# A change to a kernel

A Trainium2 kernel in raw Bass. Each change is traced through the code before it is run; then its result is given, and at the end why.

## The inputs

From the reference program:

~~~python
kernel_name = 'mk_gps_d1_gnn_r8_7035f7'
~~~

The reference program's inputs, by name, type and shape:

~~~text
x: float32 [6250, 256]
src: int32 [100000]
dst: int32 [100000]
edge_type_8: int32 [100000]
L0_gnn_bases: float32 [2, 30, 256, 256]
L0_gnn_coeffs: float32 [2, 8, 30]
L0_gnn_self_loops: float32 [2, 256, 256]
L0_mix_wq: float32 [256, 256]
L0_mix_bq: float32 [256]
L0_mix_wk: float32 [256, 256]
L0_mix_bk: float32 [256]
L0_mix_wv: float32 [256, 256]
L0_mix_bv: float32 [256]
L0_mix_wo: float32 [256, 256]
L0_mix_bo: float32 [256]
L0_ffn_router_w: float32 [32, 256]
L0_ffn_router_b: float32 [32]
L0_ffn_W1: float32 [32, 256, 64]
L0_ffn_b1: float32 [32, 64]
L0_ffn_W2: float32 [32, 64, 256]
L0_ffn_b2: float32 [32, 256]
~~~

## The kernel

This version passes the check below. Parts that the changes do not touch are left out, as marked.

~~~python
from contextlib import ExitStack
import numpy as np
import concourse.bass as bass
from concourse import mybir
F32 = mybir.dt.float32
F32R = mybir.dt.float32r
BF16 = mybir.dt.bfloat16
I32 = mybir.dt.int32
ALU = mybir.AluOpType
ACT = mybir.ActivationFunctionType
AX = mybir.AxisListType
ds = bass.ds
P = 128
N, D = 6250, 256
NB = -(-N // P)
NP = NB * P
LAST = N - (NB - 1) * P
H2 = D // P
NE = 100000
NT = -(-NE // P)
R = 8
# ... lines 22 to 24 left out
NTP = NG * TPG
RG = 16
FREE = 2
HALF = 2
ROW = D + 4
SKIP = 1 << 20
XS, XG = 16, 4
WARM = 116
HD = 32
E, HID = 32, 64
MAXT = (NP + E * (P - 1)) // P
EPS = 1e-5
PAD_DST = 8 * N
assert MAXT % XS == 0
# ... lines 39 to 44 stand in the diff
    def sb(self, name, shape, dt=F32):
        return self.ctx.enter_context(self.nc.sbuf_tensor(f"{self.tag}_{name}", shape, dt))
    def ps(self, name, shape, dt=F32):
# ... lines 48 to 58 stand in the diff
        self.xT = s.sb("xT", [P, H2, NP])
        self.dst = s.sb("dst", [P, NTP])
        self.idx = s.sb("idx", [P, NTP], I32)
        self.bound = s.sb("bound", [1, P], I32)
        self.reuse = s.sb("reuse", [1, NG - RG], I32)
        self.iota = s.sb("iota", [P, P])
        self.ident = s.sb("ident", [P, P])
        self.zero = s.sb("zero", [P, P], BF16)
        self.blockno = s.sb("blockno", [P, NB + 1])
        self.dinv = s.sb("dinv", [P, NB])
        self.kvn = s.sb("kvn", [P, H2, P + P // HD])
        self.dve_own, self.scattered = s.sem("dve_own"), s.sem("scattered")
        self.agg_sems = {n: s.sem(n) for n in ("groups_in", "gate", "ring_ok", "agg_ok", "agg_free",
                                               *(f"oh_ok{h}" for h in range(HALF)), *(f"oh_free{h}" for h in range(HALF)))}
# ... lines 73 to 80 left out
def load_weights(eng, g, wr, l, sem, lo=0, hi=D // 4):
    for q in range(4):
        at, p = (l * 4 + q) * R, q % 2 * (P // 2)
        eng.dma_start(wr[p + lo:p + hi, q // 2, :].rearrange("p (r o) -> p r o", r=R),
                      by_input(g.wrel[at:at + R, :])[lo:hi, :, :]).then_inc(sem, 16)
WEIGHTS_IN = 16 * 4
def table_rows(g, l, b):
    return g.table[l][ds(b * (P * R), P * R), :].rearrange("(p r) d -> p (r d)", r=R)
def startup(nc, g, a):
# ... lines 90 to 99 left out
    with ExitStack() as ctx:
# ... lines 101 to 108 left out
        before = s.sb("before", [P, NG - 1])
# ... lines 110 to 121 left out
        rows = s.sb("rows", [P, 2, R * D])
# ... lines 123 to 128 left out
        x_in = [s.sem(f"x_in{c}") for c in range(NCH)]
        x_pad, io, const_ok, e_in = (s.sem(n) for n in ("x_pad", "io", "const_ok", "e_in"))
        var_ok, std_ok, xn_ok, xT_ps, xT_ok = (s.sem(n) for n in ("var_ok", "std_ok", "xn_ok", "xT_ps", "xT_ok"))
        bi_ok, bi_out, bound_in = (s.sem(n) for n in ("bi_ok", "bi_out", "bound_in"))
        cf_zero, cf_in, w_ps, w_sb = (s.sem(n) for n in ("cf_zero", "cf_in", "w_ps", "w_sb"))
        wr_in = [s.sem(f"wr_in{k}") for k in range(2)]
        bs_in = [s.sem(f"bs_in{k}") for k in range(BUF)]
        w_out = [s.sem(f"w_out{k}") for k in range(2)]
        whigh_ok, wlow_ok, high_ok, low_ok, chunk_ok, chunk_free = (s.sem(n) for n in (
            "whigh_ok", "wlow_ok", "high_ok", "low_ok", "chunk_ok", "chunk_free"))
        stored = [s.sem(f"stored{k}") for k in range(2)]
        dve_own = g.dve_own
# ... lines 141 to 145 left out
        def _(eng):
# ... lines 147 to 163 left out
            for j in range(2):
                for k in range(2):
                    eng.wait_ge(w_out[k], 16 * (j + 1) * NPC // 4)
                load_weights(eng, g, rows, 0, wr_in[j], j * D // 8, (j + 1) * D // 8)
# ... lines 168 to 173 left out
            eng.dma_start(xs[0:LAST, NB - 1, :], a["x"][(NB - 1) * P:N, :]).then_inc(x_in[NCH - 1], 16)
# ... lines 175 to 177 left out
        def _(eng):
# ... lines 179 to 184 left out
            eng.iota(uio[:, :], [[1, NG - RG]], base=2, channel_multiplier=0).then_inc(io, 1)
            eng.wait_ge(xT_ps, G)
            eng.dma_start(dsti[:, :], a["dst"]).then_inc(e_in, 16)
            eng.dma_start(eti[:, :], a["edge_type_8"]).then_inc(e_in, 16)
            eng.dma_start(srci[:, :], a["src"]).then_inc(e_in, 16)
            eng.dma_start(dl[:, :], a["dst"][P - 1:P, :].to_broadcast([P, NTP])).then_inc(e_in, 16)
            eng.wait_ge(bi_ok, 1)
            eng.dma_start(g.bounds.rearrange("(p c) -> p c", c=1), bi[:, :]).then_inc(bi_out, 16)
            eng.wait_ge(bi_out, 16)
            eng.dma_start(g.bound[:, :], g.bounds.rearrange("(a w) -> a w", a=1)).then_inc(bound_in, 16)
            eng.wait_ge(bound_in, 16)
        @block.vector
        def _(eng):
# ... lines 198 to 204 stand in the diff
                    ins = V.bn_stats(st[:, j, :], xs[:, c * G + j, :])
                seq(ins)
                for j in range(G):
                    ins = V.bn_aggr(mv[:, c % 2, j, :], st[:, j, :])
                ins.then_inc(var_ok, 1)
            def norm(c):
                eng.wait_ge(std_ok, c + 1)
                seq(V.reciprocal(sd[:, c % 2, 1, :], sd[:, c % 2, 0, :]))
                for j in range(G):
                    ins = V.tensor_scalar(xs[:, c * G + j, :], xs[:, c * G + j, :], mv[:, c % 2, j, 0:1],
                                          sd[:, c % 2, 1, j:j + 1], ALU.subtract, ALU.mult)
                ins.then_inc(xn_ok, 1)
            def low_part(b):
                eng.wait_ge(high_ok, b + 1)
                if b >= 2:
                    eng.wait_ge(chunk_ok, NC * (b - 1))
                V.tensor_tensor(low[:, b % 2, :, :], g.xT[:, :, b * P:(b + 1) * P], high[:, b % 2, :, :],
                                ALU.subtract).then_inc(low_ok, 1)
# ... lines 223 to 243 left out
            for n, (lo, hi) in enumerate(CH):
                eng.wait_ge(whigh_ok, n + 1)
                V.tensor_tensor(wlow[:, :, lo:hi], rows[:, :, lo:hi], whigh[:, :, lo:hi], ALU.subtract).then_inc(wlow_ok, 1)
# ... lines 247 to 256 left out
        def _(eng):
            def turn(b):
                if b % G == 0:
                    eng.wait_ge(xn_ok, b // G + 1)
                if b >= 4 and b % 2 == 0:
                    eng.wait_ge(xT_ok, b // 2 - 1)
                for h in range(H2):
                    mm = nc.tensor.transpose(pT[:, b % 4, h * P:(h + 1) * P], xs[:, b, h * P:(h + 1) * P],
                                             g.ident[:, :])
                if b % 2 or b == NB - 1:
                    mm.then_inc(xT_ps, 1)
# ... lines 268 to 275 left out
            def multiply(b):
                eng.wait_ge(low_ok, b + 1)
                x, w = (high[:, b % 2, :, :], low[:, b % 2, :, :]), (whigh, wlow)
                for n, (lo, hi) in enumerate(CH):
                    if b == 0:
                        eng.wait_ge(wlow_ok, n + 1)
                    else:
                        eng.wait_ge(chunk_free, NC * (b - 1) + n + 1)
                    for h in range(H2):
                        for i, j in ((0, 0), (0, 1), (1, 0)):
                            mm = nc.tensor.matmul(psum[:, n, 0:hi - lo], x[i][:, h, :], w[j][:, h, lo:hi],
                                                  start=(h == i + j == 0), stop=(h == H2 - 1 and i == 1))
                    mm.then_inc(chunk_ok, 1)
# ... lines 289 to 301 left out
        def _(eng):
# ... lines 303 to 305 left out
            def turned(b):
                n = min(2, NB - b)
                eng.wait_ge(xT_ps, b // 2 + 1)
                nc.scalar.copy(g.xT[:, :, b * P:(b + n) * P].rearrange("p h (k n) -> p k h n", k=n),
                               pT[:, b % 4:b % 4 + n, :].rearrange("p k (h n) -> p k h n", h=H2)).then_inc(xT_ok, 1)
            def weights(n):
                if n >= 2:
                    eng.wait_ge(w_out[n % 2], 16 * (n // 2))
                for q in range(4):
                    i = 4 * n + q
                    eng.wait_ge(w_ps, i + 1)
                    nc.scalar.copy(wst[:, n % 2, q * 512:(q + 1) * 512], psum[0:4 * R, 6 + i % 2, :]).then_inc(w_sb, 1)
# ... lines 318 to 320 left out
            def high_part(b):
                eng.wait_ge(xT_ok, b // 2 + 1)
                nc.scalar.copy(high[:, b % 2, :, :], g.xT[:, :, b * P:(b + 1) * P]).then_inc(high_ok, 1)
            def store(b):
                if b >= 2:
                    eng.wait_ge(stored[b % 2], 16 * (b // 2))
                for n, (lo, hi) in enumerate(CH):
                    eng.wait_ge(chunk_ok, NC * b + n + 1)
                    nc.scalar.copy(rows[:, b % 2, lo:hi], psum[:, n, 0:hi - lo]).then_inc(chunk_free, 1)
                eng.wait_ge(chunk_free, NC * (b + 1))
                eng.dma_start(table_rows(g, 0, b), rows[:, b % 2, :]).then_inc(stored[b % 2], 16)
# ... lines 332 to 345 left out
            for lo, hi in CH:
                nc.scalar.copy(whigh[:, :, lo:hi], rows[:, :, lo:hi]).then_inc(whigh_ok, 1)
# ... lines 348 to 358 left out
            for k in range(2):
                eng.wait_ge(stored[k], 16 * ((NB + 1 - k) // 2))
                eng.wait_ge(w_out[k], 16 * NW // 2)
class Aggregate:
    def __init__(self, nc, s, g, l):
        self.nc, self.g, self.l = nc, g, l
        self.width = D + 1 if l == 0 else D
        self.ring = s.sb("ring", [P, RG, TPG, ROW])
# ... lines 367 to 370 left out
        self.pairs = s.sem("pairs")
        self.groups_in, self.gate, self.ring_ok = sems["groups_in"], sems["gate"], sems["ring_ok"]
        self.landed = [s.sem(f"landed{j}") for j in range(RG)]
        self.agg_ok, self.agg_free = sems["agg_ok"], sems["agg_free"]
        self.oh_ok = [sems[f"oh_ok{h}"] for h in range(HALF)]
        self.oh_free = [sems[f"oh_free{h}"] for h in range(HALF)]
    def groups_of(self, eng, b):
        return (eng.value_load(self.g.bound[0:1, ds(b, 1)], min_val=0, max_val=NG - 1),
                eng.value_load(self.g.bound[0:1, ds(b + 1, 1)], min_val=0, max_val=NG - 1))
    def count(self, eng, between=None):
        for q in range(NG):
            eng.wait_ge(self.landed[q % RG], 16 * sum(min(TPG, NT - p * TPG) for p in range(q % RG, q + 1, RG)))
            eng.sem_inc(self.groups_in, 1)
            if between:
                between(q)
    def gather(self, eng):
        for q in range(NG):
            if q >= RG and q % FREE == 0:
                last = eng.value_load(self.g.reuse[0:1, q + FREE - 1 - RG:q + FREE - RG], min_val=2, max_val=NG + NB)
                eng.wait_ge(self.pairs, last)
                eng.sem_inc(self.gate, 1)
            for t in range(min(TPG, NT - q * TPG)):
                at = q * TPG + t
                eng.indirect_dma_start(self.ring[:, q % RG, t, 0:D], None, self.g.table[self.l][:, :],
# ... lines 395 to 409 stand in the diff
        n = TPG // HALF
        q0, q1 = self.groups_of(eng, b)
        seq(self.nc.vector.tensor_scalar(self.col[:, :], self.g.iota[:, :], self.g.blockno[:, ds(b, 1)], None, ALU.add))
        with eng.Fori(q0, q1 + 1) as q:
            for h in range(HALF):
                take(eng, self.oh_free[h])
                self.nc.vector.tensor_tensor(self.oh[:, h, :, :], self.col[:, :].unsqueeze(1).to_broadcast([P, n, P]),
                                             self.g.dst[:, ds(q * TPG + h * n, n)].unsqueeze(2).to_broadcast([P, n, P]),
                                             ALU.is_equal).then_inc(self.oh_ok[h], 1)
# ... lines 419 to 425 stand in the diff
            for h in range(HALF):
                take(eng, self.oh_ok[h])
                for i in range(n):
                    t = h * n + i
                    mm = nc.tensor.matmul(pagg[:, k, 0:self.width], self.oh[:, h, i, :],
                                          self.ring[:, ds(q & (RG - 1), 1), t, 0:self.width].rearrange("p o n -> p (o n)"),
                                          start=False, stop=False, skip_group_check=True)
                    if t == 0:
                        mm.then_inc(self.pairs, 1)
                    elif i == n - 1:
                        mm.then_inc(self.oh_free[h], 1)
        nc.tensor.matmul(pagg[:, k, 0:2], g.zero[:, :], g.zero[:, 0:2], start=False, stop=True,
                         skip_group_check=True).then_inc(self.agg_ok, 1)
def gnn_first(nc, g, a):
    W = 2
    CW = R * D // (2 * W)
    with ExitStack() as ctx:
        s = Scope(nc, ctx, "gnn0")
        agg = Aggregate(nc, s, g, 0)
        rows = s.sb("rows", [P, 2, R * D])
        whigh = s.sb("whigh", [P, H2, R * D], F32R)
        wlow = s.sb("wlow", [P, H2, R * D], F32R)
        high = s.sb("high", [P, H2, P], F32R)
        low = s.sb("low", [P, H2, P], F32R)
        ws = s.sb("ws", [P, H2, D])
        own = s.sb("own", [P, D])
        x1T = s.sb("x1T", [P, 2, H2, P])
        xn = s.sb("xn", [P, D])
# ... lines 454 to 460 stand in the diff
        kf = s.sb("kf", [P, 2, D])
        vb = s.sb("vb", [P, 2, H2, P + 2])
        mask = s.sb("mask", [P, P])
        ksum = s.sb("ksum", [P, H2])
        zrow = s.sb("zrow", [P, ROW])
        pm = s.ps("pm", [P, W, 512])
        po = s.ps("po", [P, 512])
        pT = s.ps("pT", [P, 512])
        pk = s.ps("pk", [P, 512])
        pkv = s.ps("pkv", [P, 512])
# ... lines 471 to 478 stand in the diff
        dve_own = g.dve_own
        row = lambda name: a[name].rearrange("(o d) -> o d", o=1).to_broadcast([P, D])
        mat = lambda name: a[name].rearrange("(h p) d -> p h d", p=P)
        block = ctx.enter_context(nc.Block())
        @block.sync
        def _(eng):
            ZT = MAXT // XS
            def zeros(q):
                if q % 12 == 6 and q // 12 < XS:
                    c = q // 12
                    eng.dma_start(g.bucket[c * ZT * P:(c + 1) * ZT * P, :].rearrange("(t p) d -> p t d", p=P),
                                  zrow[:, :].unsqueeze(1).to_broadcast([P, ZT, ROW])).then_inc(zeroed, 16)
            load_weights(eng, g, rows, 1, wr_in)
            eng.dma_start(ws[:, :, :], a["L0_gnn_self_loops"][0].rearrange("(h p) o -> p h o", p=P)).then_inc(kv_in, 16)
            eng.dma_start(wkv[:, :, 0:D], mat("L0_mix_wk")).then_inc(kv_in, 16)
            eng.dma_start(wkv[:, :, D:2 * D], mat("L0_mix_wv")).then_inc(kv_in, 16)
            eng.dma_start(bkv[:, 0:D], row("L0_mix_bk")).then_inc(kv_in, 16)
            eng.dma_start(bkv[:, D:2 * D], row("L0_mix_bv")).then_inc(kv_in, 16)
            eng.wait_ge(zrow_ok, 2)
            agg.count(eng, zeros)
            eng.wait_ge(zeroed, 16 * XS)
            eng.wait_ge(kv_in, 80)
            eng.wait_ge(wr_in, WEIGHTS_IN)
        @block.gpsimd
        def _(eng):
            agg.gather(eng)
        @block.vector
        def _(eng):
# ... lines 507 to 532 stand in the diff
            def step(b, k, prev):
                agg.onehots(eng, b, seq)
                if prev:
                    low_part(1 - k)
                    keys(1 - k)
                finish(b, k)
                front(k)
            eng.sem_inc(p_free, 1)
            agg.begin(eng)
            V.memset(zrow[:, :], 0.0).then_inc(zrow_ok, 1)
            eng.wait_ge(zrow_ok, 1)
            V.memset(zrow[:, D:D + 1].bitcast(I32), SKIP).then_inc(zrow_ok, 1)
            seq(V.memset(vb[:, :, :, P:P + 2], 1.0))
            seq(V.memset(mask[:, :], 0.0))
            for h in range(P // HD):
                ins = V.memset(mask[h * HD:(h + 1) * HD, h * HD:(h + 1) * HD], 1.0)
            seq(ins)
            for h in range(H2):
                eng.wait_ge(split_ok, h + 1)
# ... lines 552 to 558 stand in the diff
            eng.wait_ge(kv_done, 1)
            for h in range(H2):
                V.tensor_tensor(g.kvn[:, h, 0:P], pkv[:, h * D:h * D + P], mask[:, :], ALU.mult)
                ins = V.tensor_copy(ksum[:, h:h + 1], pkv[:, h * D + P:h * D + P + 1])
            seq(ins)
            for h in range(H2):
                ins = V.tensor_scalar(g.kvn[:, h, P:], mask[:, 0:P:HD], ksum[:, h:h + 1], None, ALU.mult)
# ... lines 566 to 583 stand in the diff
                                          start=False, stop=(last and h == H2 - 1), skip_group_check=True)
# ... lines 585 to 653 stand in the diff
            for k in range(2):
                eng.sem_inc(stored[k], 16)
                eng.sem_inc(kept[k], 16)
# ... lines 657 to 675 stand in the diff
        agg = Aggregate(nc, s, g, 1)
        x1T = s.sb("x1T", [P, 2, H2, P])
        ws = s.sb("ws", [P, H2, D])
        xb = s.sb("xb", [P, 2, D])
        xf = s.sb("xf", [P, 2, D])
        on = s.sb("on", [P, 2, D])
        turned = s.sb("turned", [P, 2 * H2, P])
        rw = s.sb("rw", [P, H2, E])
        st = s.sb("st", [P, 8])
        rden = s.sb("rden", [P, 2, D // HD])
        nodei = s.sb("nodei", [P, NB], I32)
        wq = s.sb("wq", [P, H2, D])
# ... lines 688 to 694 stand in the diff
        pT = s.ps("pT", [P, 2 * H2, P])
        pq = s.ps("pq", [P, 512])
        pnd = s.ps("pnd", [P, 2, 512])
        po = s.ps("po", [P, 2, 512])
        q_in, load, node_ok = (s.sem(n) for n in ("q_in", "load", "node_ok"))
        projected, queried, grown, copied, normed = (s.sem(n) for n in ("projected", "queried", "grown", "copied", "normed"))
        xb_in, x1T_in = ([s.sem(f"{n}{k}") for k in range(2)] for n in ("xb_in", "x1T_in"))
        dve_own = g.dve_own
        FIRST, END = -5, NB + 2
        C = P // HD
# ... lines 705 to 717 stand in the diff
            eng.dma_start(bq[:, :], a["L0_mix_bq"]).then_inc(q_in, 16)
            eng.dma_start(wo[:, :, :], mat("L0_mix_wo")).then_inc(load, 16)
            eng.dma_start(ws[:, :, :], a["L0_gnn_self_loops"][1].rearrange("(h p) o -> p h o", p=P)).then_inc(load, 16)
            eng.dma_start(bo[:, :], a["L0_mix_bo"].rearrange("(o d) -> o d", o=1).to_broadcast([P, D])).then_inc(load, 16)
            eng.dma_start(rw[:, :, :], a["L0_ffn_router_w"].rearrange("(h p) e -> p h e", p=P)).then_inc(load, 16)
            agg.count(eng)
        @block.gpsimd
        def _(eng):
            eng.iota(nodei[:, :], [[P, NB]], base=0, channel_multiplier=1).then_inc(node_ok, 1)
            agg.gather(eng)
        @block.vector
        def _(eng):
# ... lines 730 to 736 stand in the diff
                j, total, feature, attended = 1 - k, there(-1), there(4), there(2)
# ... lines 738 to 754 stand in the diff
                if attended:
                    ins = V.reciprocal(rden[:, 1, :], rden[:, 0, :])
                if total:
                    ins = V.scalar_tensor_tensor(out=xb[:, j, :], in0=agg.pagg[:, j, 0:D], scalar=g.dinv[:, ds(n - 1, 1)],
                                                 in1=xb[:, j, :], op0=ALU.mult, op1=ALU.add)
                if attended or total:
                    seq(ins)
                if total:
                    eng.sem_inc(agg.agg_free, 1)
                    x2 = r.x2[:, ds(n - 1, 1), 0:D].rearrange("p o d -> p (o d)")
                    ins = V.tensor_tensor(x2, xb[:, j, :], po[:, j, 0:D], ALU.add)
                if attended:
                    ins = V.tensor_tensor(heads(on[:, k, :].rearrange("p (h w) -> p h w", h=H2)), heads(both[:, :, 0:P]),
                                          rden[:, 1, :].rearrange("p (h c) -> p h c", h=H2).unsqueeze(3)
                                          .to_broadcast([P, H2, C, HD]), ALU.mult)
                if total:
                    seq(ins)
                    seq(V.bn_stats(st[:, 0:6], x2))
                    seq(V.bn_aggr(st[:, 6:8], st[:, 0:6]))
                    V.tensor_copy(r.x2[:, ds(n - 1, 1), D + 1:D + 3], st[:, 6:8].unsqueeze(1))
                    ins = V.tensor_scalar(xf[:, k, :], x2, st[:, 6:7], None, ALU.subtract)
                if feature or attended or total:
                    ins.then_inc(normed, 1)
            V.memset(r.x2[:, :, D + 3:ROW], 0.0)
            eng.wait_ge(node_ok, 1)
            V.tensor_copy(r.x2[:, :, D:D + 1].bitcast(I32), nodei[:, :].unsqueeze(2))
            agg.begin(eng)
            eng.wait_ge(load, 64)
            steps(eng, step)
            agg.end(eng)
        @block.tensor
        def _(eng):
            def step(n, k, there):
                j = 1 - k
# ... lines 789 to 798 stand in the diff
                        mm = nc.tensor.matmul(po[:, k, 0:D], x1T[:, k, h, :], ws[:, h, :], start=False, stop=(h == H2 - 1))
                for lag, src, at in ((1, on, 0), (-2, xf, H2)):
                    if there(lag):
                        for h in range(H2):
                            mm = nc.tensor.transpose(pT[:, at + h, :], src[:, j, h * P:(h + 1) * P], g.ident[:, :])
                if there(0) and not there(3):
                    mm.then_inc(projected, 1)
                if there(-3):
                    for h in range(H2):
                        mm = nc.tensor.matmul(pq[:, D:D + E], turned[:, H2 + h, :], rw[:, h, :], start=(h == 0), stop=(h == H2 - 1))
# ... lines 809 to 815 stand in the diff
                    for h in range(H2):
                        mm = nc.tensor.matmul(pnd[:, k, h * (P + C):(h + 1) * (P + C)], qf[:, j, h, :], g.kvn[:, h, :],
                                              start=True, stop=True)
                    mm.then_inc(projected, 1)
            eng.wait_ge(q_in, 32)
            eng.wait_ge(load, 64)
            steps(eng, step)
# ... lines 823 to 832 stand in the diff
                        ins = nc.scalar.activation(qr[:, k, h, :], pq[:, h * P:(h + 1) * P], ACT.Relu, bias=bq[:, h:h + 1])
                    ins.then_inc(grown, 1)
                if there(-3):
                    ins = nc.scalar.copy(r.lg[:, ds((n - 3) * E, E)], pq[:, D:D + E])
# ... lines 837 to 852 stand in the diff
    def __init__(self, s):
        self.x2 = s.sb("x2", [P, NB, ROW])
        self.lg = s.sb("lg", [P, NB * E])
def experts(nc, g, a, r, out):
    with ExitStack() as ctx:
        s = Scope(nc, ctx, "exp")
        less = s.sb("less", [P, E, E])
        rank = s.sb("rank", [P, NB * E])
        below = s.sb("below", [P, E])
        rb = s.sb("rb", [P, E])
        mx = s.sb("mx", [P, 2, NB])
        oh = s.sb("oh", [P, NB * E], BF16)
        run = s.sb("run", [P, 2, (NB + 1) * E], BF16)
# ... lines 866 to 876 left out
        flat = g.xT[:, :, :].rearrange("p h n -> p (h n)")
# ... lines 878 to 880 left out
        ws = s.sb("ws", [P, 4, H2 * HID + 1])
        xf = s.sb("xf", [P, 8, D])
        xT = flat[:, XS * ROW:XS * ROW + 2 * D].rearrange("p (k h n) -> p k h n", k=2, h=H2)
# ... lines 884 to 886 left out
        pT, ph, py = psum[:, 0:2, :], psum[0:HID, 2:4, :], psum[:, 4:6, :]
        acc = run[:, 0, :]
        one_ok, rb_in, oh_ok, cnt_ps, rank_ps, pos_ok, tiles_ok, ones_ok = (s.sem(n) for n in (
            "one_ok", "rb_in", "oh_ok", "cnt_ps", "rank_ps", "pos_ok", "tiles_ok", "ones_ok"))
        nearly, eps_ok, std_ok = (s.sem(n) for n in ("nearly", "eps_ok", "std_ok"))
        dve_own, scattered = g.dve_own, g.scattered
        xf_ok, xT_ps, xT_ok, h_ps, h_ok, y_ps, y_ok, bank_ok = (s.sem(n) for n in (
            "xf_ok", "xT_ps", "xT_ok", "h_ps", "h_ok", "y_ps", "y_ok", "bank_ok"))
        x_in = [s.sem(f"x_in{k}") for k in range(XS // XG)]
        w_in = s.sem("w_in")
        landed = [s.sem(f"landed{k}") for k in range(XS)]
# ... lines 898 to 919 left out
        def _(eng):
# ... lines 921 to 925 left out
            for b in range(NB):
                eng.indirect_dma_start(g.bucket[:, :], bass.IndirectOffsetOnAxis(ap=posi[:, b:b + 1], axis=0),
                                       r.x2[:, b, :], None).then_inc(scattered, 16)
                if b == NB - 5:
                    eng.sem_inc(nearly, 1)
# ... lines 931 to 936 left out
        def _(eng):
            def turn(t):
                for h in range(H2):
                    mm = nc.tensor.transpose(pT[:, t % 2, h * P:(h + 1) * P], xf[:, t % 8, h * P:(h + 1) * P], g.ident[:, :])
                mm.then_inc(xT_ps, 1)
            def hidden(t):
                for h in range(H2):
                    mm = nc.tensor.matmul(ph[:, t % 2, 0:P], ws[:, t % 4, h * HID:(h + 1) * HID], xT[:, t % 2, h, :],
                                          start=(h == 0), stop=(h == H2 - 1))
                mm.then_inc(h_ps, 1)
            def result(t):
                nc.tensor.matmul(py[:, t % 2, 0:D], hT[:, t % 2, :],
                                 w2[:, ds(of[t // XG][t % XG], 1), :].rearrange("p o d -> p (o d)"),
# ... lines 950 to 953 left out
            for n, (lo, hi) in enumerate(cuts):
                nc.tensor.matmul(pr[:, n, 0:hi - lo], tri[:, :], oh[:, lo:hi], start=True, stop=False)
                mm = nc.tensor.matmul(pr[:, n, 0:hi - lo], one[:, :], acc[:, lo:hi], start=False, stop=True)
            mm.then_inc(rank_ps, 1)
# ... lines 958 to 969 left out
                if t >= 4:
                    eng.wait_ge(h_ok, t - 3)
                if 2 <= t < MAXT + 2:
                    eng.wait_ge(xT_ok, t - 1)
                if t < MAXT:
                    eng.wait_ge(xf_ok, t + 1)
                    turn(t)
                if 2 <= t < MAXT + 2:
                    hidden(t - 2)
                if t >= 4:
                    result(t - 4)
        @block.vector
        def _(eng):
# ... lines 983 to 989 stand in the diff
                if t >= 8:
                    eng.wait_ge(xT_ps, t - 7)
                x = xb[:, t % XS, :]
                V.tensor_scalar(xf[:, t % 8, :], x[:, 0:D], x[:, D + 1:D + 2], x[:, D + 2:D + 3],
                                ALU.subtract, ALU.mult).then_inc(xf_ok, 1)
            def result(t):
                eng.wait_ge(y_ps, t + 1)
                x = xb[:, t % XS, 0:D]
                V.scalar_tensor_tensor(out=x, in0=py[:, t % 2, 0:D], scalar=0.0, in1=x, op0=ALU.max, op1=ALU.add).then_inc(y_ok, 1)
            V.memset(eps[:, :], EPS).then_inc(eps_ok, 1)
            row = g.iota[:, 0:E]
            V.memset(hT[HID:HID + 1, :, :], 1.0).then_inc(ones_ok, 1)
            seq(V.tensor_tensor(less[:, :, :], row.unsqueeze(1).to_broadcast([P, E, E]),
# ... lines 1003 to 1023 left out
            eng.sem_inc(oh_ok, 1)
# ... lines 1025 to 1039 left out
            eng.sem_inc(bank_ok, 1)
# ... lines 1041 to 1055 left out
        def _(eng):
            def turned(t):
# ... lines 1058 to 1061 left out
                nc.scalar.copy(ws[:, t % 4, :].unsqueeze(1), w1[:, ds(of[-1][t % XG], 1), :])
                eng.wait_ge(xT_ps, t + 1)
                nc.scalar.copy(xT[:, t % 2, :, :], pT[:, t % 2, 0:D].rearrange("p (h n) -> p h n", h=H2)).then_inc(xT_ok, 1)
            def hidden(t):
                if t >= 2:
                    eng.wait_ge(y_ps, t - 1)
                eng.wait_ge(h_ps, t + 1)
                nc.scalar.activation(hT[0:HID, t % 2, :], ph[:, t % 2, 0:P], ACT.Relu,
                                     bias=ws[0:HID, t % 4, H2 * HID:]).then_inc(h_ok, 1)
            eng.wait_ge(eps_ok, 1)
            nc.scalar.activation(sd[:, :, :], r.x2[:, :, D + 2:D + 3], ACT.Sqrt, bias=eps[:, :]).then_inc(std_ok, 1)
            eng.wait_ge(ones_ok, 1)
            eng.wait_ge(tiles_ok, 1)
            eng.wait_ge(w_in, 32)
            of = []
            for t in range(MAXT + 2):
                if t < MAXT:
                    turned(t)
                if t >= 2:
# ... lines 1081 to 1086 stand in the diff
        nc.clear_and_free_semaphores(nc.allocated_since(had))
        nc.all_engine_barrier()
        gnn_first(nc, g, a)
        r = Routed(Scope(nc, ctx, "rt"))
        gnn_second(nc, g, a, r)
        nc.clear_and_free_semaphores(nc.allocated_since(had))
        nc.all_engine_barrier()
        experts(nc, g, a, r, out)
def by_partition(edges, fill):
    padded = np.full((NTP * P,), fill, edges.dtype)
    padded[:NE] = edges
    return np.ascontiguousarray(padded.reshape(NTP, P).T)
def kernel(**inputs):
# ... lines 1100 to 1124 left out
~~~

## The check

Each version is built for the chip and then run in the instruction-level simulator with its race detector on. The run must end, and the outputs must be finite and agree with the reference within bounds. A version can fail by a data race, a semaphore race, a deadlock, NaN or inf, wrong values, a read of memory that it has not written, or a refusal by the build. The simulator fills memory that was never written with NaN and refuses most reads of bytes that still belong to an earlier tile.

## Change 1, to the kernel above

~~~diff
--- before.py
+++ after.py
@@ -39,6 +39,10 @@
 def take(eng, sem, n=1):
     eng.wait_ge(sem, n)
     eng.sem_inc(sem, -n)
+SEEN = {}
+def reach(eng, sem, n=1):
+    SEEN[sem.name] = SEEN.get(sem.name, 0) + n
+    eng.wait_ge(sem, SEEN[sem.name])
 class Scope:
     def __init__(self, nc, ctx, tag):
         self.nc, self.ctx, self.tag = nc, ctx, tag
@@ -48,11 +52,6 @@
         return self.ctx.enter_context(self.nc.psum_tensor(f"{self.tag}_{name}", shape, dt))
     def sem(self, name):
         return self.nc.alloc_semaphore(f"{self.tag}_{name}")
-def blocks_in_twos(eng, step):
-    step(0, 0, False)
-    with eng.Fori(0, NB // 2) as i:
-        step(i * 2 + 1, 1, True)
-        step(i * 2 + 2, 0, True)
 class Shared:
     def __init__(self, nc, ctx):
         s = Scope(nc, ctx, "g")
@@ -198,7 +197,7 @@
             V = nc.vector
             def seq(ins):
                 ins.then_inc(dve_own, 1)
-                take(eng, dve_own)
+                reach(eng, dve_own)
             def stats(c):
                 eng.wait_ge(x_in[c], 16 if c < NCH - 1 else 32)
                 for j in range(G):
@@ -395,15 +394,14 @@
                                        bass.IndirectOffsetOnAxis(ap=self.g.idx[:, at:at + 1], axis=0)
                                        ).then_inc(self.landed[q % RG], 16)
     def begin(self, eng):
-        eng.sem_inc(self.agg_free, 2)
         for h in range(HALF):
             eng.sem_inc(self.oh_free[h], 1)
         if self.l == 0:
+            eng.sem_inc(self.agg_free, 2)
             for j in range(RG):
                 ins = self.nc.vector.memset(self.ring[:, j, :, D:ROW], 1.0)
             ins.then_inc(self.ring_ok, 1)
     def end(self, eng):
-        take(eng, self.agg_free, 2)
         for h in range(HALF):
             take(eng, self.oh_free[h])
     def onehots(self, eng, b, seq):
@@ -419,7 +417,7 @@
     def sum(self, eng, b, k):
         nc, g, pagg, n = self.nc, self.g, self.pagg, TPG // HALF
         q0, q1 = self.groups_of(eng, b)
-        take(eng, self.agg_free)
+        reach(eng, self.agg_free)
         nc.tensor.matmul(pagg[:, k, 0:2], g.zero[:, :], g.zero[:, 0:2], start=True, stop=False, skip_group_check=True)
         with eng.Fori(q0, q1 + 1) as q:
             eng.wait_ge(self.groups_in, q + 1)
@@ -454,7 +452,6 @@
         dm = s.sb("dm", [P, 1])
         wkv = s.sb("wkv", [P, H2, 2 * D])
         bkv = s.sb("bkv", [P, 2 * D])
-        cut = s.sb("cut", [P, 2, H2, P])
         kt = s.sb("kt", [P, 2, D])
         ke = s.sb("ke", [P, 2, D])
         kr = s.sb("kr", [P, 2, D])
@@ -471,8 +468,8 @@
         wr_in, kv_in, zrow_ok, zeroed = (s.sem(n) for n in ("wr_in", "kv_in", "zrow_ok", "zeroed"))
         xn_ok, xT_ps, high_ok, low_ok, split_ok = (s.sem(n) for n in ("xn_ok", "xT_ps", "high_ok", "low_ok", "split_ok"))
         chunk_ok, chunk_free, rows_ok = (s.sem(n) for n in ("chunk_ok", "chunk_free", "rows_ok"))
-        cut_ok, p_ok, p_free, kt_ok, er_ok, kf_ok, kv_done = (s.sem(n) for n in (
-            "cut_ok", "p_ok", "p_free", "kt_ok", "er_ok", "kf_ok", "kv_done"))
+        p_ok, p_free, kt_ok, er_ok, kf_ok, kv_done = (s.sem(n) for n in (
+            "p_ok", "p_free", "kt_ok", "er_ok", "kf_ok", "kv_done"))
         own_ps, own_ok, x1T_ok = (s.sem(n) for n in ("own_ps", "own_ok", "x1T_ok"))
         kept = [s.sem(f"kept{k}") for k in range(2)]
         stored = [s.sem(f"stored{k}") for k in range(2)]
@@ -507,26 +504,26 @@
             V = nc.vector
             def seq(ins):
                 ins.then_inc(dve_own, 1)
-                take(eng, dve_own)
+                reach(eng, dve_own)
             def low_part(k):
-                take(eng, high_ok)
+                reach(eng, high_ok)
                 V.tensor_tensor(low[:, :, :], x1T[:, k, :, :], high[:, :, :],
                                 ALU.subtract).then_inc(low_ok, 1)
             def keys(k):
-                take(eng, er_ok)
+                reach(eng, er_ok)
                 V.scalar_tensor_tensor(out=kf[:, k, :], in0=ke[:, k, :], scalar=1.0, in1=kr[:, k, :],
                                        op0=ALU.min, op1=ALU.add).then_inc(kf_ok, 1)
             def finish(b, k):
-                take(eng, agg.agg_ok)
+                reach(eng, agg.agg_ok)
                 seq(V.tensor_scalar(dm[:, :], agg.pagg[:, k, D:D + 1], 1.0, None, ALU.max))
                 seq(V.reciprocal(g.dinv[:, ds(b, 1)], dm[:, :]))
-                take(eng, own_ok)
+                reach(eng, own_ok)
                 seq(V.scalar_tensor_tensor(out=xn[:, :], in0=agg.pagg[:, k, 0:D], scalar=g.dinv[:, ds(b, 1)],
                                            in1=own[:, :], op0=ALU.mult, op1=ALU.add))
                 eng.sem_inc(agg.agg_free, 1)
                 V.tensor_scalar(xn[:, :], xn[:, :], 0.0, None, ALU.max).then_inc(xn_ok, 1)
             def front(k):
-                take(eng, p_ok)
+                reach(eng, p_ok)
                 V.tensor_tensor(kt[:, k, :], pk[:, 0:D], bkv[:, 0:D], ALU.add).then_inc(kt_ok, 1)
                 V.tensor_tensor(vb[:, k, :, 0:P], pk[:, D:2 * D].rearrange("p (h n) -> p h n", h=H2),
                                 bkv[:, D:2 * D].rearrange("p (h n) -> p h n", h=H2), ALU.add).then_inc(p_free, 1)
@@ -552,7 +549,8 @@
                 ins = V.tensor_tensor(wlow[:, h, :], rows[:, h, :], whigh[:, h, :], ALU.subtract)
             ins.then_inc(split_ok, 1)
             eng.wait_ge(kv_in, 80)
-            blocks_in_twos(eng, step)
+            for b in range(NB):
+                step(b, b % 2, b > 0)
             low_part((NB - 1) % 2)
             keys((NB - 1) % 2)
             agg.end(eng)
@@ -566,18 +564,17 @@
             seq(ins)
         @block.tensor
         def _(eng):
-            def own(k):
-                take(eng, cut_ok)
+            def own(b):
                 for h in range(H2):
-                    mm = nc.tensor.matmul(po[:, 0:D], cut[:, k, h, :], ws[:, h, :], start=(h == 0), stop=(h == H2 - 1))
+                    mm = nc.tensor.matmul(po[:, 0:D], g.xT[:, h, b * P:(b + 1) * P], ws[:, h, :], start=(h == 0), stop=(h == H2 - 1))
                 mm.then_inc(own_ps, 1)
-            def project(k):
-                take(eng, p_free)
+            def project(b):
+                reach(eng, p_free)
                 for h in range(H2):
-                    mm = nc.tensor.matmul(pk[:, :], cut[:, k, h, :], wkv[:, h, :], start=(h == 0), stop=(h == H2 - 1))
+                    mm = nc.tensor.matmul(pk[:, :], g.xT[:, h, b * P:(b + 1) * P], wkv[:, h, :], start=(h == 0), stop=(h == H2 - 1))
                 mm.then_inc(p_ok, 1)
             def outer(k, last=False):
-                take(eng, kf_ok)
+                reach(eng, kf_ok)
                 n = LAST if last else P
                 for h in range(H2):
                     mm = nc.tensor.matmul(pkv[:, h * D:h * D + P + 2], kf[0:n, k, h * P:(h + 1) * P], vb[0:n, k, h, :],
@@ -585,69 +582,66 @@
                 if last:
                     mm.then_inc(kv_done, 1)
             def multiply():
-                take(eng, low_ok)
+                reach(eng, low_ok)
                 x, w = (high, low), (whigh, wlow)
                 for n in range(2 * W):
-                    take(eng, chunk_free)
+                    reach(eng, chunk_free)
                     for h in range(H2):
                         for i, j in ((0, 0), (0, 1), (1, 0)):
                             mm = nc.tensor.matmul(pm[:, n % W, 0:CW], x[i][:, h, :], w[j][:, h, n * CW:(n + 1) * CW],
                                                   start=(h == i + j == 0), stop=(h == H2 - 1 and i == 1))
                     mm.then_inc(chunk_ok, 1)
             def step(b, k, prev):
-                own(k)
+                own(b)
                 agg.sum(eng, b, k)
-                project(k)
+                project(b)
                 if prev:
                     outer(1 - k)
                     multiply()
-                take(eng, xn_ok)
+                reach(eng, xn_ok)
                 for h in range(H2):
                     mm = nc.tensor.transpose(pT[:, h * P:(h + 1) * P], xn[:, h * P:(h + 1) * P], g.ident[:, :])
                 mm.then_inc(xT_ps, 1)
-            take(eng, agg.ring_ok)
+            reach(eng, agg.ring_ok)
             eng.wait_ge(kv_in, 80)
             eng.wait_ge(split_ok, H2 + 1)
             nc.tensor.matmul(pkv[:, 0:2], g.zero[:, :], g.zero[:, 0:2], start=True, stop=False, skip_group_check=True)
-            blocks_in_twos(eng, step)
+            for b in range(NB):
+                step(b, b % 2, b > 0)
             outer((NB - 1) % 2, last=True)
             multiply()
             eng.sem_inc(agg.groups_in, -NG)
         @block.scalar
         def _(eng):
             def high_part(k):
-                take(eng, kept[k], 16)
-                take(eng, xT_ps)
+                reach(eng, kept[k], 16)
+                reach(eng, xT_ps)
                 nc.scalar.copy(x1T[:, k, :, :], pT[:, 0:D].rearrange("p (h n) -> p h n", h=H2)).then_inc(x1T_ok, 1)
-                take(eng, x1T_ok)
+                reach(eng, x1T_ok)
                 nc.scalar.copy(high[:, :, :], x1T[:, k, :, :]).then_inc(high_ok, 1)
             def keep(b, k):
                 eng.dma_start(g.x1T[ds(b * P, P), :], x1T[:, k, :, :].rearrange("p h n -> p (h n)")).then_inc(kept[k], 16)
             def own_part():
-                take(eng, own_ps)
+                reach(eng, own_ps)
                 nc.scalar.copy(own[:, :], po[:, 0:D]).then_inc(own_ok, 1)
-            def cut_part(b, k):
-                nc.scalar.copy(cut[:, k, :, :], g.xT[:, :, ds(b * P, P)]).then_inc(cut_ok, 1)
             def store(b, k):
-                take(eng, stored[k], 16)
+                reach(eng, stored[k], 16)
                 for n in range(2 * W):
-                    take(eng, chunk_ok)
+                    reach(eng, chunk_ok)
                     ins = nc.scalar.copy(rows[:, k, n * CW:(n + 1) * CW], pm[:, n % W, 0:CW])
                     ins.then_inc(chunk_free if n < 2 * W - 1 else rows_ok, 1)
-                take(eng, rows_ok)
+                reach(eng, rows_ok)
                 eng.sem_inc(chunk_free, 1)
                 eng.dma_start(table_rows(g, 1, b), rows[:, k, :]).then_inc(stored[k], 16)
-            def step(b, k, prev, more=True):
+            def step(b, k, prev):
                 if prev:
                     high_part(1 - k)
                 own_part()
-                if more:
-                    cut_part(b + 1, 1 - k)
                 if prev:
                     keep(b - 1, 1 - k)
                 if prev:
                     store(b - 1, 1 - k)
-                take(eng, kt_ok)
+                reach(eng, kt_ok)
                 nc.scalar.activation(ke[:, k, :], kt[:, k, :], ACT.Exp)
                 nc.scalar.activation(kr[:, k, :], kt[:, k, :], ACT.Relu).then_inc(er_ok, 1)
             eng.sem_inc(chunk_free, W)
@@ -657,19 +651,14 @@
             eng.wait_ge(wr_in, WEIGHTS_IN)
             for h in range(H2):
                 nc.scalar.copy(whigh[:, h, :], rows[:, h, :]).then_inc(split_ok, 1)
-            cut_part(0, 0)
-            step(0, 0, False)
-            with eng.Fori(0, NB // 2 - 1) as i:
-                step(i * 2 + 1, 1, True)
-                step(i * 2 + 2, 0, True)
-            step(NB - 2, 1, True)
-            step(NB - 1, 0, True, more=False)
+            for b in range(NB):
+                step(b, b % 2, b > 0)
             high_part((NB - 1) % 2)
             store(NB - 1, (NB - 1) % 2)
             keep(NB - 1, (NB - 1) % 2)
             for k in range(2):
-                eng.wait_ge(stored[k], 16)
-                eng.wait_ge(kept[k], 16)
+                reach(eng, stored[k], 16)
+                reach(eng, kept[k], 16)
 def gnn_second(nc, g, a, r):
     with ExitStack() as ctx:
         s = Scope(nc, ctx, "gnn1")
@@ -688,7 +677,7 @@
         wo = s.sb("wo", [P, H2, D])
         bo = s.sb("bo", [P, D])
         bq = s.sb("bq", [P, H2])
-        cut = s.sb("cut", [P, H2, P])
+        idle = s.sb("idle", [P, 1])
         qe = s.sb("qe", [P, 2, H2, P])
         qr = s.sb("qr", [P, 2, H2, P])
         qf = s.sb("qf", [P, 2, H2, P])
@@ -705,13 +694,8 @@
         mat = lambda name: a[name].rearrange("(h p) d -> p h d", p=P)
         block = ctx.enter_context(nc.Block())
         def steps(eng, step):
-            for n in range(FIRST, 4):
-                step(n, n % 2, lambda lag, n=n: 0 <= n + lag < NB)
-            with eng.Fori(0, (NB - 10) // 2) as i:
-                step(i * 2 + 4, 0, lambda lag: True)
-                step(i * 2 + 5, 1, lambda lag: True)
-            for n in range(4 + (NB - 10) // 2 * 2, END + 1):
-                step(n, n % 2, lambda lag, n=n: 0 <= n + lag < NB)
+            for n in range(FIRST, END + 1):
+                step(n, n % 2, lambda lag: 0 <= n + lag < NB)
         @block.sync
         def _(eng):
             eng.dma_start(wq[:, :, :], mat("L0_mix_wq")).then_inc(q_in, 16)
@@ -730,7 +714,7 @@
             V = nc.vector
             def seq(ins):
                 ins.then_inc(dve_own, 1)
-                take(eng, dve_own)
+                reach(eng, dve_own)
             def heads(ap):
                 return ap.rearrange("p h (c e) -> p h c e", e=HD)
             def step(n, k, there):
@@ -738,17 +722,17 @@
                 if there(0):
                     agg.onehots(eng, n, seq)
                 if there(2) or there(-1):
-                    take(eng, projected)
+                    reach(eng, projected)
                 if feature:
-                    take(eng, grown)
+                    reach(eng, grown)
                     ins = V.scalar_tensor_tensor(out=qf[:, k, :, :], in0=qe[:, j, :, :], scalar=1.0, in1=qr[:, j, :, :],
                                                  op0=ALU.min, op1=ALU.add)
                 if attended:
                     both = pnd[:, j, 0:H2 * (P + C)].rearrange("p (h w) -> p h w", h=H2)
                     ins = V.tensor_scalar(rden[:, 0, :].rearrange("p (h c) -> p h c", h=H2), both[:, :, P:P + C], 1e-6, None, ALU.add)
                 if total:
-                    take(eng, agg.agg_ok)
-                    take(eng, xb_in[j], 16)
+                    reach(eng, agg.agg_ok)
+                    reach(eng, xb_in[j], 16)
                     ins = V.tensor_tensor(xb[:, j, :], xb[:, j, :], bo[:, :], ALU.add)
                 if attended or total:
                     seq(ins)
@@ -789,10 +773,11 @@
                 if there(0):
                     agg.sum(eng, n, k)
                 if there(3) or there(1) or there(-2):
-                    take(eng, normed)
-                take(eng, copied)
+                    reach(eng, normed)
+                if n > FIRST:
+                    reach(eng, copied)
                 if there(0):
-                    take(eng, x1T_in[k], 16)
+                    reach(eng, x1T_in[k], 16)
                     for h in range(H2):
                         nc.tensor.matmul(po[:, k, 0:D], turned[:, h, :], wo[:, h, :], start=(h == 0), stop=False)
                     for h in range(H2):
@@ -809,7 +794,7 @@
                 if there(5):
                     for o in range(H2):
                         for h in range(H2):
-                            mm = nc.tensor.matmul(pq[:, o * P:(o + 1) * P], wq[:, h, o * P:(o + 1) * P], cut[:, h, :],
+                            mm = nc.tensor.matmul(pq[:, o * P:(o + 1) * P], wq[:, h, o * P:(o + 1) * P], g.xT[:, h, (n + 5) * P:(n + 6) * P],
                                                   start=(h == 0), stop=(h == H2 - 1))
                 mm.then_inc(queried, 1)
                 if there(3):
@@ -823,10 +808,8 @@
             eng.sem_inc(agg.groups_in, -NG)
         @block.scalar
         def _(eng):
-            def cut_of(n):
-                return nc.scalar.copy(cut[:, :, :], g.xT[:, :, ds(n * P, P)])
             def step(n, k, there):
-                take(eng, queried)
+                reach(eng, queried)
                 if there(5):
                     for h in range(H2):
                         nc.scalar.activation(qe[:, k, h, :], pq[:, h * P:(h + 1) * P], ACT.Exp, bias=bq[:, h:h + 1])
@@ -837,16 +820,15 @@
                 lo, hi = (0 if there(1) else H2), (2 * H2 if there(-2) else H2)
                 if lo < hi:
                     ins = nc.scalar.copy(turned[:, lo:hi, :], pT[:, lo:hi, :])
-                if there(6):
-                    ins = cut_of(n + 6)
-                if not isinstance(n, int) or n < END:
+                else:
+                    ins = nc.scalar.copy(idle[:, :], bq[:, 0:1])
+                if n < END:
                     ins.then_inc(copied, 1)
                 if there(0):
-                    rows = LAST if isinstance(n, int) and n == NB - 1 else P
+                    rows = LAST if n == NB - 1 else P
                     eng.dma_start(xb[0:rows, k, :], a["x"][ds(n * P, rows), :]).then_inc(xb_in[k], 16)
                 if there(1):
                     eng.dma_start(x1T[:, 1 - k, :, :].rearrange("p h n -> p (h n)"), g.x1T[ds((n + 1) * P, P), :]).then_inc(x1T_in[1 - k], 16)
-            cut_of(0).then_inc(copied, 1)
             eng.wait_ge(q_in, 32)
             steps(eng, step)
 class Routed:
@@ -983,7 +965,7 @@
             V = nc.vector
             def seq(ins):
                 ins.then_inc(dve_own, 1)
-                take(eng, dve_own)
+                reach(eng, dve_own)
             def norm(t):
                 if t % XG == 0:
                     eng.wait_ge(x_in[t % XS // XG], 16 * (t // XS + 1))
@@ -1081,6 +1063,7 @@
                     hidden(t - 2)
 def program(nc, a, out):
     with ExitStack() as ctx:
+        SEEN.clear()
         g = Shared(nc, ctx)
         had = nc.snapshot_sems()
         startup(nc, g, a)
~~~

### Trace

**Step 1. The hunks in order.**
- `reach` and `SEEN`: a cumulative wait target per semaphore name, kept at build time.
- `blocks_in_twos` removed.
- Startup `seq`: `take` becomes `reach` on `dve_own`.
- `begin`/`end`: the two credits of `agg_free` are given in layer 0 only and never taken back.
- `sum`: `reach` on `agg_free`.
- `gnn_first`: buffer `cut` and semaphore `cut_ok` removed; `own` and `project` read `g.xT`; waits become `reach`; loops unrolled over `NB` = 49.
- `gnn_second`: `cut` removed, `idle` [P, 1] added; `steps` unrolled; the first `copied` wait and its increment removed; the query matmul reads `g.xT`.
- Experts `seq`: `reach`. `program`: `SEEN.clear()`.

**Step 2. Can `reach` sit in a runtime loop, where its constant would go stale?** The remaining `Fori(q0, q1 + 1)` bodies use `take` on `oh_free` and `oh_ok` and a plain `wait_ge(self.groups_in, q + 1)`. `seq` in `onehots` and `reach(eng, self.agg_free)` stand before their loops. Block loops are now Python loops. No printed `reach` repeats at run time.

**Step 3. Does one semaphore have two waiting engines that share a `SEEN` count?** Vector alone: `high_ok`, `er_ok`, `agg_ok`, `own_ok`, `p_ok`, `projected`, `grown`, `xb_in`, `dve_own`. Tensor alone: `p_free`, `kf_ok`, `low_ok`, `chunk_free`, `xn_ok`, `ring_ok`, `agg_free`, `normed`, `copied`, `x1T_in`. Scalar alone: `kept`, `xT_ps`, `x1T_ok`, `own_ps`, `stored`, `chunk_ok`, `rows_ok`, `kt_ok`, `queried`. Each has a single consumer, so the totals equal the old wait-and-subtract pairs.

**Step 4. Semaphores that live through the clears.** `had` is taken after `Shared`, so `dve_own` and the `agg_sems` keep their values, and `SEEN` keeps theirs. Startup's uses of `dve_own` outside `seq` would lie in left-out lines; the printed ones are consistent.
`agg_free`: layer 0 gives 2 and then 49, total 51; `sum` waits for 1 to 49. Layer 1 waits for 50 and 51, which hold at once, then 52 needs its first `sem_inc` after a total. Block 2 in layer 1 reuses `pagg[:, 0]` after block 0's evacuation, so the two-deep credit is right.
`agg_ok`: 49 after layer 0, and vector's first layer 1 wait is 50. `ring_ok` has one increment and one wait.

**Step 5. `stored` and `kept`: are two DMAs ever in flight on one semaphore?** Scalar gives 16, and `store(0, 0)` waits for 16 before its DMA. `store(2, 0)` waits for 32, reached only when that DMA has landed in full. For k = 0 there are 25 DMAs: final value 416, and the last `reach` is the 26th, 416. For k = 1 there are 24: 400 and 400. `kept` counts alike. The DMA page's rule that only the full increment means landed is met with a single DMA per semaphore outstanding.

**Step 6. `chunk_free`.** Start 2; each `store` adds three copy increments and a `sem_inc` placed after `reach(eng, rows_ok)`. Chunk i (counted over blocks) waits for i + 1, so copies up to i - 2 have finished; that copy is the last reader of `pm[:, i % 2]`. First trip i = 0, 1 pass on credit, i = 2 needs copy 0, and the last, i = 195, needs 196. Correct.

**Step 7. `cut_ok` is gone: what now stops `own(b)` from overwriting `po` while scalar still copies block b-1?** Formerly `cut_part` followed `own_part` on scalar and gave that order. Now tensor's step b-1 ends with `reach(eng, xn_ok)` before the transposes. Vector signals `xn_ok` in `finish(b-1)` after `reach(eng, own_ok)`, and `own_ok` is raised by `nc.scalar.copy(own[:, :], po[:, 0:D])` on completion. With b = 1: `xn_ok` >= 1 implies `own_ok` >= 1, hence the copy out of `po` is done. At b = 48 the targets are 48. No same-bank PE/ACT collision arises, which the Trainium skill's PSUM page would make an error.
The `own` buffer: its rewrite for block b needs `own_ps` b+1, after the same `xn_ok`, which follows vector's `seq`-fenced read.

**Step 8. Other orders that might have rested on `cut_ok`.** `pk`: `project(b)` waits on `p_free`, raised by vector's second read, behind the first in strict FIFO. `pT`: the transpose of block b follows `multiply()`, whose `low_ok` follows `high_ok` of b-1, which follows `x1T_ok`. `xn`: `finish(b)` waits `agg_ok`, raised by a PE instruction after the block b-1 transposes. `high`: `store(b-1)` passes all four `chunk_ok` before the next `high_part`. Each has its own line.

**Step 9. The new operands.** `g.xT[:, h, b * P:(b + 1) * P]` is F32, 128 columns, partitions 0 to 127, in SBUF: legal as stationary beside F32 `ws` and `wkv`. The last slice is 6144:6272, and `NP` = 6272. Startup's `turned` writes these bytes, followed by a barrier; `flat` in experts reuses them only after the later barrier. No printed line of either layer writes them.
In `gnn_second`, old step n copied block n+6 for step n+1, whose projection is block (n+1)+5. The new slice `(n + 5) * P` agrees: n = -5 gives 0, n = 43 gives 48.

**Step 10. `copied` and `idle`.** Steps run -5 to 51. Scalar increments for n < 51: 56. Tensor waits for n > -5: 56. Step n+1 waits for scalar's step n, as before, protecting `pq`, `pT` and `turned`.
At n = -5, `lo` = `hi` = 2, so `idle` carries the increment, behind the `pq` reads in scalar's FIFO. It reads `bq`, loaded under `wait_ge(q_in, 32)`. From n = -1 the `turned` copy carries it. Consecutive `idle` writes are separated: `queried` of step n comes after tensor's wait for `copied` of step n-1. Step 51 writes `idle` without an increment, and none is awaited.

**Step 11. `gnn_second` counts.** `projected`: raised for n = -3 to 48, 52 times; awaited for -2 to 49, 52 times. `normed`: raised for -4 to 49, awaited for -3 to 50, 54 each. So `queried` of n+2 follows vector's step n+1, which consumed `xb_in[n % 2]` before its next DMA. `x1T_in` is likewise consumed at step n-1 before scalar's step n reissues it. The lambda over `n` is called only within its own iteration.

**Step 12. Do the unrolled `value_load` pairs exhaust registers?** Vector and tensor now load 98 values per layer. `zeros` must reach q = 186, so `NG` is at least 187, and `gather` already makes about 90 unrolled `value_load` calls per layer on one engine. Here each pair is dead after its loop, and no outer loop register remains.

**Step 13. Weighing.** No fault follows from the printed lines. The riskiest new access is `own(b)` writing `po` without `cut_ok`; `reach(eng, xn_ok)` through `reach(eng, own_ok)` closes it. Remaining doubt lies in left-out uses of `dve_own` and in registers. The forecast is that the version will pass.

Verdict before the run: it passes the check (chance of passing: 88 in 100).

### Result

The version passed the check. It also gave the right result on a Trainium2 chip.

## Why change 1 passed

A near version failed with a data race:

~~~text
RaceCondition: Single-core race (core 0)
READ(table1) without proper synchronization with prior op WRITE(table1) that updates gnn0_stored1 to 400, but this READ only waited on gnn0_stored1 >= 384. Both are SDMA packets (numbered per (queue, engine) ring, over the whole run, in the order their producers registered them): prior is packets on HWDGE queue of Activation (qActDynamicHW) engines 0,1,2,3,4,5,6,7,8,9,10,11,12,13,14,15 (#168 on engine 0); current is packet #788 on SWDGE queue 0 (qPoolDynamic) engine 7: different DMA queues, and nothing but a waited semaphore orders packets across queues. Remedy: wait the earlier DMA's semaphor [cut]
[cut]
~~~

From that version to this one:

~~~diff
--- before.py
+++ after.py
@@ -658,6 +658,6 @@
             keep(NB - 1, (NB - 1) % 2)
             for k in range(2):
-                eng.wait_ge(stored[k], 16)
-                eng.wait_ge(kept[k], 16)
+                reach(eng, stored[k], 16)
+                reach(eng, kept[k], 16)
 def gnn_second(nc, g, a, r):
     with ExitStack() as ctx:
~~~

The place where this change could most easily break is the tail of scalar's program in `gnn_first`. With `take`, each wait subtracted 16, so a closing wait for 16 meant the last DMA had landed. `reach` never subtracts, so the target must grow with the semaphore.

For k = 1, one `eng.sem_inc(stored[k], 16)` and 24 block stores bring `stored[1]` to 400. `store` itself waits 24 times, up to 384, each before its own DMA starts. Only `reach(eng, stored[k], 16)` in the tail asks for 400. For k = 0 the figures are 416, 400 and 416.

The near version kept `eng.wait_ge(stored[k], 16)`, which the credit alone satisfies. Its message gives these numbers: the write of table1 updates `gnn0_stored1` to 400, and the read waited only for 384. The write is `eng.dma_start(table_rows(g, 1, b), ...)` on the Activation queue, by the count block 47. The read is layer 1's `indirect_dma_start` on the Pool queue.

The deciding rule, in the message and the Trainium skill's DMA page, is that DMAs on different queues are ordered only by a waited completion semaphore. The near version had the same stale wait on `kept` and on `stored[0]`; by the code it leaves those last DMAs unordered too, though the part of the message shown names only `gnn0_stored1`.

The trace in hindsight. The forecast was right. Step 5 decided it: "the last `reach` is the 26th, 416. For k = 1 there are 24: 400 and 400" recounts exactly, and 400 is the figure in the near version's message. The step did not name layer 1's gather of table1 as the reader this protects, and step 13 ranked `po` as the riskiest access instead. 

Step 12 rested partly on a guess about registers, and step 4 left startup's unseen uses of `dve_own` open. The pass settles both for this version: it built, and it ran without a race or a hang. The chip run is reported separately as right.

To carry over. When waits that subtract are turned into cumulative targets, recount every plain `wait_ge` left on the same semaphore, above all the closing waits that hold back a later phase's DMA on another queue; a closing wait that is to show that the last DMA on its semaphore has landed must equal the final total, initial credit included.
